# A change to a kernel

A Trainium2 kernel in raw Bass. Each change is traced through the code before it is run; then its result is given, and at the end why.

## The inputs

From the reference program:

~~~python
kernel_name = 'mk_adaln_d1_jaxref_r8_62244c'
_drawn_inputs = setup_inputs
def setup_inputs(seed: int=0):
    np.random.seed(seed)
    _w = jnp.asarray
    def _L0_attn_setup():
        import jax, jax.numpy as jnp
        import numpy as np
        HEADS = 16
        DIM_HEAD = 64
        EPS = 1e-08
        key = jax.random.key(seed)
        ks = jax.random.split(key, 5)
        B, N, D = (2, 256, 128)
        inner = HEADS * DIM_HEAD
        return {'x': jax.random.normal(ks[0], (B, N, D), jnp.float32), 'Wq': jax.random.normal(ks[1], (D, inner), jnp.float32) * D ** (-0.5), 'Wkv': jax.random.normal(ks[2], (D, 2 * inner), jnp.float32) * D ** (-0.5), 'Wo': jax.random.normal(ks[3], (inner, D), jnp.float32) * inner ** (-0.5), 'bo': jax.random.normal(ks[4], (D,), jnp.float32) * 0.02}
    _L0_attn_in = _L0_attn_setup()
    def _L0_ffn_setup():
        import jax, jax.numpy as jnp
        import numpy as np
        BLOCK = 16
        _GRID = jnp.array([0.0, 0.5, 1.0, 1.5, 2.0, 3.0, 4.0, 6.0], dtype=jnp.float32)
        _MID = jnp.array([0.25, 0.75, 1.25, 1.75, 2.5, 3.5, 5.0], dtype=jnp.float32)
        def fp4_quant_dequant(x):
            shape = x.shape
            xb = x.reshape(shape[:-1] + (shape[-1] // BLOCK, BLOCK))
            scale = jnp.max(jnp.abs(xb), axis=-1, keepdims=True) / 6.0
            scale = jnp.maximum(scale, jnp.float32(1e-12))
            xn = xb / scale
            idx = jnp.searchsorted(_MID, jnp.abs(xn))
            q = _GRID[idx] * jnp.sign(xn) * scale
            return q.reshape(shape)
        def fp4_linear(x, w):
            xq = fp4_quant_dequant(x)
            wq = fp4_quant_dequant(w)
            return jnp.einsum('bsk,nk->bsn', xq, wq)
        key = jax.random.key(seed)
        k1, k2, k3, k4 = jax.random.split(key, 4)
        H, I = (128, 352)
        x = jax.random.normal(k1, (4, 512, H), dtype=jnp.float32)
        w_gate = jax.random.normal(k2, (I, H), dtype=jnp.float32) * 0.02
        w_up = jax.random.normal(k3, (I, H), dtype=jnp.float32) * 0.02
        w_down = jax.random.normal(k4, (H, I), dtype=jnp.float32) * 0.02
        return {'x': x, 'w_gate': w_gate, 'w_up': w_up, 'w_down': w_down}
    _L0_ffn_in = _L0_ffn_setup()
    _L0_c = _w((lambda *s: np.random.randn(*s).astype(np.float32) * 0.05)(32, 128))
    _L0_wmod = _w((lambda *s: np.random.randn(*s).astype(np.float32) * 0.05)(128, 6 * 128) * 128 ** (-0.5))
    _d = {'L0_attn_x': _L0_attn_in['x'], 'L0_attn_Wq': _L0_attn_in['Wq'], 'L0_attn_Wkv': _L0_attn_in['Wkv'], 'L0_attn_Wo': _L0_attn_in['Wo'], 'L0_attn_bo': _L0_attn_in['bo'], 'L0_ffn_w_gate': _L0_ffn_in['w_gate'], 'L0_ffn_w_up': _L0_ffn_in['w_up'], 'L0_ffn_w_down': _L0_ffn_in['w_down'], 'L0_c': _L0_c, 'L0_wmod': _L0_wmod}
    _x0 = _d['L0_attn_x']
    _d['L0_attn_x'] = jax.random.normal(jax.random.fold_in(jax.random.key(seed), 1), (32, 256, 128), dtype=_x0.dtype)
    del _x0
    return _d
def setup_inputs(seed=0):
    import zlib
    import numpy as np
    out = dict(_drawn_inputs(seed))
    spreads = {}
    factors = {'L0_attn_bo': 8.0, 'L0_ffn_w_gate': 8.0, 'L0_ffn_w_up': 8.0, 'L0_ffn_w_down': 8.0}
    for name, (base, spread) in spreads.items():
        noise = np.random.default_rng([zlib.crc32(name.encode()), seed]).standard_normal(out[name].shape)
        drawn = base * np.exp(spread * noise) if base else spread * noise
        out[name] = jnp.asarray(drawn.astype(out[name].dtype))
    for name, factor in factors.items():
        out[name] = (out[name] * factor).astype(out[name].dtype)
    return out
~~~

## The kernel

This version passes the check below.

~~~python
from contextlib import ExitStack
import concourse.bass as bass
from concourse import mybir
ALU = mybir.AluOpType
ACT = mybir.ActivationFunctionType
AX = mybir.AxisListType
F32 = mybir.dt.float32
BF16 = mybir.dt.bfloat16
F32R = mybir.dt.float32r
I32 = mybir.dt.int32
P = 128
BLOCK = 16
EXPONENT = 0x7F800000
ROUND = 1.5 * 2.0 ** 22
TIE_DOWN = 1.0 - 2.0 ** -23
MASKED = -1.0e38
SOFTMAX_EPS = 1e-8
LN_EPS = 1e-5
UNITS = 8
class Steps:
    def __init__(self, eng, sem, per_batch=0, batch=0, done=0):
        self.eng, self.sem, self.base, self.count = eng, sem, per_batch * batch, done
    def __call__(self, instruction):
        instruction.then_inc(self.sem, 1)
        self.count += 1
        self.eng.wait_ge(self.sem, self.base + self.count)
def spread(scales, blocks):
    return scales.unsqueeze(2).to_broadcast([P, blocks, BLOCK])
def both_tiles(row):
    return row.unsqueeze(1).to_broadcast([P, 2, P])
def by_block(t, blocks):
    return t[:, 0:blocks * BLOCK].rearrange("p (b k) -> p b k", k=BLOCK)
def quantize_scales(nc, step, src, blocks, amax, scale, inverse):
    step(nc.vector.tensor_reduce(amax[:, 0:blocks], by_block(src, blocks), AX.X, ALU.max, apply_absolute_value=True))
    step(nc.vector.tensor_scalar(scale[:, 0:blocks], amax[:, 0:blocks], 1.0 / 6.0, 1e-12, ALU.mult, ALU.max))
    step(nc.vector.reciprocal(inverse[:, 0:blocks], scale[:, 0:blocks]))
def quantize_magic(nc, step, src, blocks, inverse, y, magic):
    n = blocks * BLOCK
    step(nc.vector.scalar_tensor_tensor(by_block(y, blocks), by_block(src, blocks), TIE_DOWN,
                                        spread(inverse[:, 0:blocks], blocks), ALU.mult, ALU.mult))
    step(nc.vector.tensor_scalar(magic[:, 0:n].bitcast(I32), y[:, 0:n].bitcast(I32), EXPONENT, None, ALU.bitwise_and))
    step(nc.vector.tensor_scalar(magic[:, 0:n], magic[:, 0:n], 1.0, ROUND, ALU.max, ALU.mult))
def quantize_round(eng, step, dst, blocks, scale, y, magic):
    n = blocks * BLOCK
    step(eng.tensor_tensor(y[:, 0:n], y[:, 0:n], magic[:, 0:n], ALU.add))
    step(eng.tensor_tensor(y[:, 0:n], y[:, 0:n], magic[:, 0:n], ALU.subtract))
    step(eng.tensor_tensor(by_block(dst, blocks), by_block(y, blocks), spread(scale[:, 0:blocks], blocks), ALU.mult))
SCALE_STEPS, MAGIC_STEPS, ROUND_STEPS = 3, 3, 3
QUANT_STEPS = SCALE_STEPS + MAGIC_STEPS
LN_STEPS = 4
X1_STEPS = LN_STEPS + 1
def adaln_block(nc, x, w_q, w_kv, w_o, b_o, w_gate, w_up, w_down, cond, w_mod, out):
    B, N, D = x.shape
    INNER = w_q.shape[1]
    I = w_gate.shape[0]
    DH = INNER // (2 * UNITS)
    SCALE = float(DH) ** -0.5
    TILES = N // P
    KCH = [min(P, I - k) for k in range(0, I, P)]
    IP = P * len(KCH)
    assert D == P and TILES == 2 and DH == 64 and I % BLOCK == 0 and INNER == 8 * P
    HALF = INNER // 2
    WB = 2 * len(KCH) * P + I
    x_v = x.rearrange("b (t p) c -> b p t c", p=P)
    out_v = out.rearrange("b (t p) c -> b p t c", p=P)
    with ExitStack() as ctx:
        def sb(name, shape, dt=F32):
            return ctx.enter_context(nc.sbuf_tensor(name, shape, dt))
        def sem(name):
            return ctx.enter_context(nc.semaphore(name))
        wq = sb("wq", [P, INNER])
        wkv = sb("wkv", [P, 2 * INNER])
        wo = sb("wo", [P, UNITS, P])
        wq_r = [sb(f"wq_r{n}", [P, INNER], F32R) for n in range(2)]
        wkv_r = [sb(f"wkv_r{n}", [P, 2 * INNER], F32R) for n in range(2)]
        wgu_r = [sb(f"wgu_r{n}", [P, 2, IP], F32R) for n in range(2)]
        wd_t = sb("wd_t", [P, len(KCH), P])
        ident = sb("ident", [P, P])
        ident_b = sb("ident_b", [P, P], BF16)
        later_b = sb("later_b", [P, P], BF16)
        mod_t = sb("mod_t", [P, 2, B])
        expo = sb("expo", [P, 2])
        ln_eps = sb("ln_eps", [P, 2])
        tick = sb("tick", [P, 1])
        wf = sb("wf", [P, WB])
        wfq = sb("wfq", [P, WB])
        qy_w = sb("qy_w", [P, WB])
        qm_w = sb("qm_w", [P, WB])
        amax_w = sb("amax_w", [P, WB // BLOCK])
        scale_w = sb("scale_w", [P, WB // BLOCK])
        inv_w = sb("inv_w", [P, WB // BLOCK])
        c_in = sb("c_in", [B, P])
        c_act = sb("c_act", [B, P])
        c_t = sb("c_t", [P, B])
        w_mod_s = sb("w_mod_s", [P, 6 * P])
        bo_rows = sb("bo_rows", [B, P])
        mod_r = sb("mod_r", [B, 6, P])
        gates = sb("gates", [B, 4, 2, P])
        rows = sb("rows", [B, 5, P])
        x_in = sb("x_in", [P, 2, P])
        x_res = sb("x_res", [P, 2, P])
        x_gb = sb("x_gb", [P, 2, P])
        mod_a = sb("mod_a", [P, 4, P])
        mod_b = sb("mod_b", [P, P])
        stats1 = sb("stats1", [P, 2, 6])
        mv1 = sb("mv1", [P, 2, 2])
        var1 = sb("var1", [P, 2])
        rstd1 = sb("rstd1", [P, 2])
        stats2 = sb("stats2", [P, 2, 6])
        mv2 = sb("mv2", [P, 2, 2])
        var2 = sb("var2", [P, 2])
        rstd2 = sb("rstd2", [P, 2])
        xn = sb("xn", [P, 2, P])
        h_t = sb("h_t", [P, N])
        h_r = [sb(f"h_r{n}", [P, N], F32R) for n in range(2)]
        qk_parts = sb("qk_parts", [P, 2, 2, 2, N], F32R)
        stack = sb("stack", [P, 4, 2, 3, N], F32R)
        v = sb("v", [P, TILES, INNER])
        neg_max = sb("neg_max", [P, 2, 4])
        den = sb("den", [P, 2, 4])
        den_eps = sb("den_eps", [P, 2, 4])
        r_den = sb("r_den", [P, 2, 4])
        probs = sb("probs", [P, 4, 2, 3 * P])
        probs_t = sb("probs_t", [P, 2, 2, 3 * P])
        o_t = sb("o_t", [P, UNITS, N])
        attn = sb("attn", [P, 2, P])
        x1 = sb("x1", [P, 2, P])
        x1_keep = sb("x1_keep", [P, 2, P])
        xn2 = sb("xn2", [P, 2 * P])
        h2a = sb("h2a", [P, 2 * P])
        h2 = sb("h2", [P, 2 * P])
        xq = sb("xq", [P, 2 * P])
        xq_r = [sb(f"xq_r{n}", [P, N], F32R) for n in range(2)]
        qy = [sb(f"qy{n}", [P, I]) for n in range(3)]
        qm = [sb(f"qm{n}", [P, I]) for n in range(3)]
        amax = [sb(f"amax{n}", [P, I // BLOCK]) for n in range(3)]
        scale = [sb(f"scale{n}", [P, I // BLOCK]) for n in range(3)]
        inverse = [sb(f"inverse{n}", [P, I // BLOCK]) for n in range(3)]
        th = sb("th", [P, 2, I])
        sg = sb("sg", [P, 2, I])
        hh = sb("hh", [P, 2, I])
        hq = sb("hq", [P, 2, IP])
        hq_t = sb("hq_t", [P, 2, IP])
        ffn = sb("ffn", [P, 2, P])
        y_out = sb("y_out", [P, 2, P])
        ps_s = ctx.enter_context(nc.psum_tensor("ps_s", [P, 3, 512], F32))
        ps_t = ctx.enter_context(nc.psum_tensor("ps_t", [P, 2, 512], F32))
        ps_o = ctx.enter_context(nc.psum_tensor("ps_o", [P, 512], F32))
        ps_m = [ctx.enter_context(nc.psum_tensor(f"ps_m{n}", [P, 512], F32)) for n in range(2)]
        def scores_bank(u, h):
            return u % 2 if h == 0 else 2
        mod_rows = nc.dram_tensor("mod_rows", [B, 5, P], F32, kind="Internal").ap()
        attn_w_in = sem("attn_w_in")
        wo_in = sem("wo_in")
        ffn_w_in = sem("ffn_w_in")
        cond_in = sem("cond_in")
        rows_out = sem("rows_out")
        x_loaded = sem("x_loaded")
        res_loaded = sem("res_loaded")
        mod_a_loaded = sem("mod_a_loaded")
        mod_b_loaded = sem("mod_b_loaded")
        stored = sem("stored")
        stacked = [sem(f"stacked{n}") for n in range(2)]
        pool_setup = sem("pool_setup")
        setup_act = sem("setup_act")
        setup_dve = sem("setup_dve")
        setup_pe = sem("setup_pe")
        qk_full = sem("qk_full")
        v_full = sem("v_full")
        xt_full = sem("xt_full")
        s_full = sem("s_full")
        masked = sem("masked")
        pt_full = sem("pt_full")
        o_full = sem("o_full")
        wo_full = sem("wo_full")
        xqt_full = sem("xqt_full")
        gate_full = sem("gate_full")
        up_full = sem("up_full")
        hqt_full = sem("hqt_full")
        down_full = sem("down_full")
        qk_high = sem("qk_high")
        qk_ready = sem("qk_ready")
        v_ready = sem("v_ready")
        ht_ready = sem("ht_ready")
        hr_ready = sem("hr_ready")
        max_ready = sem("max_ready")
        exp_done = sem("exp_done")
        eps_added = sem("eps_added")
        rden_ready = sem("rden_ready")
        probs_ready = sem("probs_ready")
        pt0_ready = sem("pt0_ready")
        pt1_ready = sem("pt1_ready")
        ot_ready = sem("ot_ready")
        wo_scaled = sem("wo_scaled")
        xqt_ready = sem("xqt_ready")
        tanh_ready = sem("tanh_ready")
        gated = sem("gated")
        h_ready = sem("h_ready")
        hqt_ready = sem("hqt_ready")
        down_scaled = sem("down_scaled")
        ln1_steps = sem("ln1_steps")
        ln1_pool = sem("ln1_pool")
        ticks = sem("ticks")
        xn_ready = sem("xn_ready")
        xgb_ready = sem("xgb_ready")
        x1_steps = sem("x1_steps")
        ln2_pool = sem("ln2_pool")
        xn2_ready = sem("xn2_ready")
        h2a_ready = sem("h2a_ready")
        h2_ready = sem("h2_ready")
        kept = sem("kept")
        xq_steps = sem("xq_steps")
        hq_steps = [sem(f"hq_steps{k}") for k in range(2)]
        xq_round = sem("xq_round")
        hq_round = [sem(f"hq_round{k}") for k in range(2)]
        y_ready = sem("y_ready")
        class Has:
            def __init__(self, i):
                known = isinstance(i, int)
                self.attn = not known or 0 <= i < B
                self.next = not known or -1 <= i < B - 1
                self.next2 = not known or -1 <= i < B - 2
                self.prev = not known or 0 <= i - 1 < B
                self.prev2 = not known or 0 <= i - 2 < B
                self.i = i
            def unit(self, u):
                return self.attn if u >= 0 else self.prev
            def after(self, u):
                return not isinstance(self.i, int) or UNITS * self.i + u >= 0
        def iterations(eng, body, last=B - 1):
            for i in range(-1, 3):
                body(i)
            with eng.Fori(3, last) as i:
                body(i)
            for i in range(last, B + 2):
                body(i)
        PLACES = {(u, "a"): ("qk", 0, u + 2) if u < 6 else ("qk", -1, u - 6) for u in range(UNITS)}
        PLACES |= {
            (0, "b"): ("xqt", 2, 0), (0, "c"): ("gate", 2, 0), (1, "b"): ("up", 2, 0), (1, "c"): ("gate", 2, 1),
            (2, "b"): ("up", 2, 1), (3, "b"): ("wo", 1, 0), (3, "c"): ("v", 0, 2), (4, "b"): ("hqt", 2, 0),
            (4, "c"): ("v", 0, 3), (5, "b"): ("xt", -1, 0), (5, "c"): ("hqt", 2, 1), (6, "c"): ("down", 2, 0),
            (7, "b"): ("v", -1, 0), (7, "c"): ("v", -1, 1)}
        assert len(PLACES) % 2 == 0
        def shared_steps(i):
            steps = []
            for at in ([i - 1] if not isinstance(i, int) or i > -1 else []) + [i]:
                for n, place in enumerate(sorted(PLACES)):
                    kind, behind, part = PLACES[place]
                    if not isinstance(at, int) or 0 <= at - behind < B:
                        steps.append((at is i, place, kind, at - behind, part, n % 2))
            found = {}
            for n, (now, place, kind, b, part, bank) in enumerate(steps):
                if now:
                    same = [x for x in steps[:n] if x[5] == bank]
                    found[place] = (kind, b, part, bank, same[-1][2:5] if same else None)
            return found
        UNIT_STACKED = 16 * 6
        STACKED = UNIT_STACKED * UNITS // 2
        PARTS = {"qk": UNITS, "v": 4, "hqt": 2, "wo": 1, "down": 1, "xqt": 1, "xt": 1, "gate": 2, "up": 2}
        READ = {"qk": (qk_ready, UNITS), "v": (v_ready, 4), "hqt": (hqt_ready, 2), "wo": (wo_scaled, 1),
                "down": (down_scaled, 1), "xqt": (xqt_ready, 2), "xt": (ht_ready, 1), "gate": (gated, 2),
                "up": (h_ready, 2)}
        SETUP_CACT = 2
        SETUP_CT = SETUP_CACT + 1
        SETUP_MODT = SETUP_CT + 2
        SETUP_ROWS = SETUP_MODT + 2 + 2 + 2 * 4 + 1
        SETUP_WFQ = SETUP_ROWS + 4 + QUANT_STEPS + ROUND_STEPS
        SETUP_DONE = SETUP_WFQ + 2 * 2 + len(KCH) + 1 + 2 * 2
        POOL_SETUP = 7
        block = ctx.enter_context(nc.Block())
        @block.sync
        def _(sp):
            sp.dma_start(x_in[:, :, :], x_v[0]).then_inc(x_loaded, 16)
            sp.dma_start(c_in[:, :], cond).then_inc(cond_in, 16)
            sp.dma_start(w_mod_s[:, :], w_mod).then_inc(cond_in, 16)
            sp.dma_start(bo_rows[:, :], b_o.partition_broadcast(B)).then_inc(cond_in, 16)
            sp.dma_start(wq[:, :], w_q).then_inc(attn_w_in, 16)
            sp.dma_start(wkv[:, :], w_kv).then_inc(attn_w_in, 16)
            sp.dma_start(wo[:, :, :], w_o.rearrange("(u p) c -> p u c", p=P)).then_inc(wo_in, 16)
            for n, w in enumerate((w_gate, w_up)):
                for k, rows_k in enumerate(KCH):
                    at = (n * len(KCH) + k) * P
                    sp.dma_start(wf[0:rows_k, at:at + P], w[k * P:k * P + rows_k, :]).then_inc(ffn_w_in, 16)
            sp.dma_start(wf[:, WB - I:WB], w_down).then_inc(ffn_w_in, 16)
            sp.wait_ge(setup_dve, SETUP_ROWS)
            sp.dma_start(mod_rows, rows[:, :, :]).then_inc(rows_out, 16)
            sp.wait_ge(rows_out, 16)
            def stack_unit(b, u):
                sp.wait_ge(qk_ready, UNITS * b + u + 1)
                done = stacked[u % 2]
                for h in range(2):
                    src = qk_parts[h * DH:(h + 1) * DH, u % 2].rearrange("p n m j -> p (n m) j").bitcast(F32)
                    top, bottom = (stack[half, u % 4, h].bitcast(F32) for half in (slice(0, DH), slice(DH, P)))
                    sp.dma_start(bottom[:, :, :], src[:, 1:4, :]).then_inc(done, 16)
                    sp.dma_start(top[:, 1:3, :], src[:, 2:4, :]).then_inc(done, 16)
                    sp.dma_start(top[:, 0, :], src[:, 0, :]).then_inc(done, 16)
            def body(i):
                has = Has(i)
                for u in range(UNITS):
                    if u < 6 and has.attn:
                        stack_unit(i, u + 2)
                    if u >= 6 and has.next:
                        stack_unit(i + 1, u - 6)
                    if u == 5 and has.next2:
                        sp.wait_ge(xn_ready, 2 * (i + 2))
                        sp.dma_start(x_in[:, :, :], x_v[i + 2]).then_inc(x_loaded, 16)
                    if u == 5 and has.attn:
                        if has.prev:
                            sp.wait_ge(xgb_ready, i)
                            sp.wait_ge(h2_ready, i)
                        sp.dma_start(x_res[:, :, :], x_v[i]).then_inc(res_loaded, 16)
                        sp.dma_start(mod_a[:, :, :], mod_rows[i, 0:4].partition_broadcast(P)).then_inc(mod_a_loaded, 16)
                    if u == 7 and has.prev2:
                        sp.wait_ge(y_ready, i - 1)
                        sp.dma_start(out_v[i - 2], y_out[:, :, :]).then_inc(stored, 16)
                    if u == 7 and has.prev:
                        if has.prev2:
                            sp.wait_ge(down_scaled, i - 1)
                        sp.dma_start(mod_b[:, :], mod_rows[i - 1, 4].partition_broadcast(P)).then_inc(mod_b_loaded, 16)
            iterations(sp, body, B - 2)
            sp.wait_ge(stored, 16 * B)
        @block.gpsimd
        def _(pool):
            init = Steps(pool, pool_setup)
            init(nc.gpsimd.memset(ident[:, :], 0.0))
            init(nc.gpsimd.memset(later_b[:, :], 0.0))
            init(nc.gpsimd.affine_select(out=ident[:, :], in_=ident[:, :], compare_op=ALU.not_equal, fill=1.0, base=0,
                                         pattern=[[-1, P]], channel_multiplier=1))
            init(nc.gpsimd.tensor_copy(ident_b[:, :], ident[:, :]))
            init(nc.gpsimd.affine_select(out=later_b[:, :], in_=later_b[:, :], compare_op=ALU.is_ge, fill=MASKED, base=0,
                                         pattern=[[-1, P]], channel_multiplier=1))
            init(nc.gpsimd.memset(expo[:, :], -0.5))
            init(nc.gpsimd.memset(ln_eps[:, :], LN_EPS))
            def normalize(b, has, u):
                par = u % 2
                pool.wait_ge(rden_ready, UNITS * b + u + 1)
                for h in range(2):
                    for t in range(2):
                        cols = probs[:, u % 4, h, t * P:(1 + 2 * t) * P]
                        s = 2 * h + t
                        if s == 0:
                            nc.gpsimd.tensor_tensor(cols, cols, r_den[:, par, 0:1].to_broadcast([P, P]), ALU.mult)
                        else:
                            ins = nc.gpsimd.tensor_scalar(cols, cols, r_den[:, par, s:s + 1], 1.0, ALU.mult, ALU.mult)
                    ins.then_inc(probs_ready, 1)
            def rstd(b, steps, stats_ready, counts, mv, var, r):
                pool.wait_ge(stats_ready, counts)
                nc.gpsimd.tensor_tensor(var[:, :], mv[:, :, 1], ln_eps[:, :], ALU.add).then_inc(steps, 1)
                pool.wait_ge(steps, 2 * b + 1)
                nc.gpsimd.tensor_tensor(r[:, :], var[:, :], expo[:, :], ALU.pow).then_inc(steps, 1)
            def body(i):
                has = Has(i)
                for u in range(UNITS):
                    if u == 1 and has.prev:
                        pool.wait_ge(res_loaded, 16 * i)
                        pool.wait_ge(mod_a_loaded, 16 * i)
                        if has.prev2:
                            pool.wait_ge(x1_steps, X1_STEPS * (i - 2) + 1)
                        nc.gpsimd.tensor_tensor(x_gb[:, :, :], x_res[:, :, :], both_tiles(mod_a[:, 1, :]),
                                                ALU.add).then_inc(xgb_ready, 1)
                    if u == 1 and has.next:
                        rstd(i + 1, ln1_pool, ln1_steps, LN_STEPS * (i + 2), mv1, var1, rstd1)
                    if u == 4 and has.prev:
                        rstd(i - 1, ln2_pool, x1_steps, X1_STEPS * i, mv2, var2, rstd2)
                    if u in (2, 3) and has.prev2:
                        round_hidden(i - 2, u - 2)
                    if u == 5 and has.prev:
                        pool.wait_ge(xn2_ready, 2 * i)
                        xn2_v, h2a_v, h2_v = (t[:, :].rearrange("p (t c) -> p t c", t=2) for t in (xn2, h2a, h2))
                        nc.gpsimd.tensor_tensor(h2a_v, xn2_v, both_tiles(mod_a[:, 2, :]), ALU.mult).then_inc(h2a_ready, 1)
                        pool.wait_ge(h2a_ready, i)
                        if has.prev2:
                            pool.wait_ge(xq_steps, QUANT_STEPS * (i - 1))
                        nc.gpsimd.tensor_tensor(h2_v, h2a_v, both_tiles(mod_a[:, 3, :]), ALU.add).then_inc(h2_ready, 1)
                    if u == 7 and has.prev:
                        if has.prev2:
                            pool.wait_ge(y_ready, i - 1)
                        pool.wait_ge(wo_scaled, i)
                        nc.gpsimd.tensor_tensor(x1_keep[:, :, :], attn[:, :, :], x_gb[:, :, :], ALU.add).then_inc(kept, 1)
                        pool.wait_ge(xq_steps, QUANT_STEPS * i)
                        if has.prev2:
                            pool.wait_ge(xqt_full, i - 1)
                        quantize_round(nc.gpsimd, Steps(pool, xq_round, ROUND_STEPS, i - 1), xq, 2 * P // BLOCK, scale[0],
                                       qy[0], qm[0])
                    if has.unit(u - 1):
                        normalize(i, has, u - 1)
            def round_hidden(b, k):
                pool.wait_ge(hq_steps[k], QUANT_STEPS * (b + 1))
                if not isinstance(b, int) or b > 0:
                    pool.wait_ge(hqt_full, 2 * b)
                quantize_round(nc.gpsimd, Steps(pool, hq_round[k], ROUND_STEPS, b), hq[:, k, :], I // BLOCK, scale[k + 1],
                               qy[k + 1], qm[k + 1])
            iterations(pool, body)
        @block.scalar
        def _(act):
            act.wait_ge(cond_in, 48)
            nc.scalar.activation(c_act[:, :], c_in[:, :], ACT.Tanh, scale=0.5).then_inc(setup_act, 1)
            act.wait_ge(setup_dve, SETUP_MODT)
            def body(i):
                has = Has(i)
                shared = shared_steps(i)
                for u in range(UNITS):
                    def shared_reads(u, place):
                        kind, b, k, bank, _ = shared.get((u, place), (None, 0, 0, 0, None))
                        if kind == "qk":
                            act.wait_ge(qk_full, UNITS * b + k + 1)
                            if not isinstance(b, int) or UNITS * b + k >= 2:
                                act.wait_ge(stacked[k % 2], STACKED * b + UNIT_STACKED * (k // 2))
                            nc.scalar.copy(qk_parts[:, k % 2, :, 0, :], ps_m[bank][:, :].rearrange("p (n j) -> p n j", n=2)
                                           ).then_inc(qk_high, 1)
                        elif kind == "v":
                            act.wait_ge(v_full, 4 * b + k + 1)
                            half, t = k // 2, k % 2
                            nc.scalar.copy(v[:, t, half * HALF:(half + 1) * HALF], ps_m[bank][:, :]).then_inc(v_ready, 1)
                        elif kind == "hqt":
                            act.wait_ge(hqt_full, 2 * b + k + 1)
                            nc.scalar.copy(hq_t[:, k, :], ps_m[bank][:, 0:IP]).then_inc(hqt_ready, 1)
                        elif kind == "xt":
                            act.wait_ge(xt_full, b + 1)
                            nc.scalar.activation(h_t[:, :], ps_m[bank][:, 0:N], ACT.Identity, bias=mod_t[:, 0, bass.ds(b, 1)],
                                                 scale=mod_t[:, 1, bass.ds(b, 1)]).then_inc(ht_ready, 1)
                        elif kind == "gate":
                            act.wait_ge(gate_full, 2 * b + k + 1)
                            nc.scalar.activation(th[:, k, :], ps_m[bank][:, 0:I], ACT.Tanh, scale=0.5).then_inc(tanh_ready, 1)
                    shared_reads(u, "a")
                    shared_reads(u, "b")
                    if has.unit(u - 2):
                        act.wait_ge(pt_full, 16 * i + 2 * (u - 2) + 2)
                        nc.scalar.copy(probs_t[:, u % 2, 1, :], ps_t[:, 1, 0:3 * P]).then_inc(pt1_ready, 1)
                    shared_reads(u, "c")
                    if has.attn:
                        par = u % 2
                        for h in range(2):
                            act.wait_ge(masked, 16 * i + 2 * u + h + 1)
                            for t in range(2):
                                if h == 0 and t == 0 and has.after(u - 4):
                                    act.wait_ge(pt_full, 16 * i + 2 * (u - 4) + 2)
                                s = 2 * h + t
                                ins = nc.scalar.activation(
                                    probs[:, u % 4, h, t * P:(1 + 2 * t) * P],
                                    ps_s[:, scores_bank(u, h), t * N:t * N + (1 + t) * P], ACT.Exp,
                                    bias=neg_max[:, par, s:s + 1], accum_out=den[:, par, s:s + 1])
                            ins.then_inc(exp_done, 1)
                    if has.unit(u - 3):
                        act.wait_ge(o_full, UNITS * i + (u - 3) + 1)
                        nc.scalar.copy(o_t[:, (u - 3) % UNITS, :], ps_o[:, 0:N]).then_inc(ot_ready, 1)
            iterations(act, body)
        @block.vector
        def _(dve):
            def split(step, src, parts):
                step(nc.vector.tensor_copy(parts[0], src))
                step(nc.vector.tensor_tensor(parts[1], src, parts[0], ALU.subtract))
            step = Steps(dve, setup_dve)
            dve.wait_ge(setup_act, 1)
            step(nc.vector.scalar_tensor_tensor(c_act[:, :], c_act[:, :], 1.0, c_in[:, :], ALU.add, ALU.mult))
            step(nc.vector.tensor_scalar(c_act[:, :], c_act[:, :], 0.5, None, ALU.mult))
            assert step.count == SETUP_CACT
            dve.wait_ge(setup_pe, 1)
            step(nc.vector.tensor_copy(c_t[:, :], ps_m[0][:, 0:B]))
            assert step.count == SETUP_CT
            dve.wait_ge(setup_pe, 4)
            step(nc.vector.tensor_copy(mod_t[:, 0, :], ps_m[0][:, 0:B]))
            step(nc.vector.tensor_scalar(mod_t[:, 1, :], ps_m[0][:, B:2 * B], 1.0, None, ALU.add))
            assert step.count == SETUP_MODT
            for n in range(2):
                step(nc.vector.tensor_copy(mod_r[:, 3 * n:3 * n + 3, :], ps_t[0:B, n, 0:3 * P]))
            step(nc.vector.tensor_copy(rows[:, 3, :], mod_r[:, 3, :]))
            step(nc.vector.tensor_scalar(rows[:, 2, :], mod_r[:, 4, :], 1.0, None, ALU.add))
            for n, (src, dst) in enumerate(((2, 0), (5, 4))):
                g, sign, mag = mod_r[:, src, :], gates[:, 2 * n, 0, :], gates[:, 2 * n + 1, 0, :]
                step(nc.vector.tensor_scalar(sign, g, 0.0, 2.0, ALU.is_ge, ALU.mult))
                step(nc.vector.scalar_tensor_tensor(mag, g, -1.0, g, ALU.mult, ALU.max))
                step(nc.vector.tensor_scalar(gates[:, 2 * n + 1, 1, :], mag, 0.25, None, ALU.max))
                step(nc.vector.scalar_tensor_tensor(rows[:, dst, :], sign, -1.0, gates[:, 2 * n + 1, 1, :], ALU.add, ALU.mult))
            step(nc.vector.tensor_tensor(rows[:, 1, :], rows[:, 0, :], bo_rows[:, :], ALU.mult))
            assert step.count == SETUP_ROWS
            for n in range(2):
                at = (n * len(KCH) + len(KCH) - 1) * P
                step(nc.vector.memset(wf[KCH[-1]:P, at:at + P], 0.0))
            step(nc.vector.memset(hq[:, 0, I:IP], 0.0))
            step(nc.vector.memset(hq[:, 1, I:IP], 0.0))
            dve.wait_ge(ffn_w_in, 16 * (2 * len(KCH) + 1))
            quantize_scales(nc, step, wf, WB // BLOCK, amax_w, scale_w, inv_w)
            quantize_magic(nc, step, wf, WB // BLOCK, inv_w, qy_w, qm_w)
            quantize_round(nc.vector, step, wfq, WB // BLOCK, scale_w, qy_w, qm_w)
            assert step.count == SETUP_WFQ
            for n in range(3):
                dve.wait_ge(setup_pe, 5 + n)
                if n < 2:
                    split(step, ps_s[:, 1 + n, 0:IP], [w[:, n, :] for w in wgu_r])
                else:
                    for k, rows_k in enumerate(KCH):
                        step(nc.vector.tensor_copy(wd_t[0:rows_k, k, :], ps_t[0:rows_k, 0, k * P:k * P + P]))
            dve.wait_ge(pool_setup, POOL_SETUP)
            dve.wait_ge(attn_w_in, 32)
            step(nc.vector.tensor_scalar(wq[:, :], wq[:, :], SCALE, None, ALU.mult))
            split(step, wq[:, :], [w[:, :] for w in wq_r])
            split(step, wkv[:, :], [w[:, :] for w in wkv_r])
            assert step.count == SETUP_DONE
            def body(i):
                has = Has(i)
                shared = shared_steps(i)
                def shared_reads(u, place):
                    kind, b, k, bank, _ = shared.get((u, place), (None, 0, 0, 0, None))
                    if kind == "qk":
                        dve.wait_ge(qk_high, UNITS * b + k + 1)
                        nc.vector.tensor_tensor(qk_parts[:, k % 2, :, 1, :], ps_m[bank][:, :].rearrange("p (n j) -> p n j", n=2),
                                                qk_parts[:, k % 2, :, 0, :], ALU.subtract).then_inc(qk_ready, 1)
                    elif kind == "xqt":
                        dve.wait_ge(xqt_full, b + 1)
                        split(Steps(dve, xqt_ready, 2, b), ps_m[bank][:, 0:N], [w[:, :] for w in xq_r])
                    elif kind == "gate":
                        dve.wait_ge(tanh_ready, 2 * b + k + 1)
                        nc.vector.scalar_tensor_tensor(sg[:, k, :], th[:, k, :], 1.0, ps_m[bank][:, 0:I], ALU.add,
                                                       ALU.mult).then_inc(gated, 1)
                    elif kind == "up":
                        dve.wait_ge(up_full, 2 * b + k + 1)
                        dve.wait_ge(gated, 2 * b + k + 1)
                        nc.vector.scalar_tensor_tensor(hh[:, k, :], sg[:, k, :], 0.5, ps_m[bank][:, 0:I], ALU.mult,
                                                       ALU.mult).then_inc(h_ready, 1)
                    elif kind == "wo":
                        dve.wait_ge(wo_full, b + 1)
                        dve.wait_ge(mod_a_loaded, 16 * (b + 1))
                        if has.prev2:
                            dve.wait_ge(kept, i - 1)
                        nc.vector.tensor_tensor(attn[:, :, :], ps_m[bank][:, 0:N].rearrange("p (t c) -> p t c", t=2),
                                                both_tiles(mod_a[:, 0, :]), ALU.mult).then_inc(wo_scaled, 1)
                        dve.wait_ge(wo_scaled, b + 1)
                        dve.wait_ge(xgb_ready, b + 1)
                        nc.vector.tensor_tensor(x1[:, :, :], attn[:, :, :], x_gb[:, :, :], ALU.add).then_inc(x1_steps, 1)
                    elif kind == "down":
                        dve.wait_ge(down_full, b + 1)
                        dve.wait_ge(mod_b_loaded, 16 * (b + 1))
                        nc.vector.tensor_tensor(ffn[:, :, :], ps_m[bank][:, 0:N].rearrange("p (t c) -> p t c", t=2),
                                                both_tiles(mod_b[:, :]), ALU.mult).then_inc(down_scaled, 1)
                        dve.wait_ge(down_scaled, b + 1)
                        dve.wait_ge(kept, b + 1)
                        if not isinstance(b, int) or b > 0:
                            dve.wait_ge(stored, 16 * b)
                        nc.vector.tensor_tensor(y_out[:, :, :], ffn[:, :, :], x1_keep[:, :, :], ALU.add).then_inc(y_ready, 1)
                def layer_norm_stats(src, stats, mv, steps, done):
                    for t in range(2):
                        nc.vector.bn_stats(stats[:, t, :], src[:, t, :]).then_inc(steps, 1)
                    dve.wait_ge(steps, done + 2)
                    nc.vector.memset(tick[:, :], 0.0).then_inc(ticks, 1)
                    for t in range(2):
                        nc.vector.bn_aggr(mv[:, t, :], stats[:, t, :]).then_inc(steps, 1)
                def hidden_scales(b, k):
                    dve.wait_ge(h_ready, 2 * b + k + 1)
                    if not isinstance(b, int) or b > 0:
                        dve.wait_ge(hq_round[k], ROUND_STEPS * b)
                    quantize_scales(nc, Steps(dve, hq_steps[k], QUANT_STEPS, b), hh[:, k, :], I // BLOCK, amax[k + 1],
                                    scale[k + 1], inverse[k + 1])
                def hidden_magic(b, k):
                    quantize_magic(nc, Steps(dve, hq_steps[k], QUANT_STEPS, b, SCALE_STEPS), hh[:, k, :], I // BLOCK,
                                   inverse[k + 1], qy[k + 1], qm[k + 1])
                def between(u):
                    if u in (1, 2) and has.prev2:
                        hidden_scales(i - 2, u - 1)
                        hidden_magic(i - 2, u - 1)
                    if u == 0 and has.next:
                        dve.wait_ge(x_loaded, 16 * (i + 2))
                        layer_norm_stats(x_in, stats1, mv1, ln1_steps, LN_STEPS * (i + 1))
                    if u == 4 and has.next:
                        dve.wait_ge(ln1_pool, 2 * (i + 2))
                        for t in range(2):
                            nc.vector.tensor_scalar(xn[:, t, :], x_in[:, t, :], mv1[:, t, 0:1], rstd1[:, t:t + 1],
                                                    ALU.subtract, ALU.mult).then_inc(xn_ready, 1)
                    if u == 3 and has.prev:
                        dve.wait_ge(x1_steps, X1_STEPS * (i - 1) + 1)
                        layer_norm_stats(x1, stats2, mv2, x1_steps, X1_STEPS * (i - 1) + 1)
                    if u == 4 and has.prev:
                        dve.wait_ge(ln2_pool, 2 * i)
                        for t in range(2):
                            nc.vector.tensor_scalar(xn2[:, t * P:t * P + P], x1[:, t, :], mv2[:, t, 0:1], rstd2[:, t:t + 1],
                                                    ALU.subtract, ALU.mult).then_inc(xn2_ready, 1)
                    if u == 6 and has.prev:
                        dve.wait_ge(h2_ready, i)
                        if has.prev2:
                            dve.wait_ge(xq_round, ROUND_STEPS * (i - 1))
                        quantize_scales(nc, Steps(dve, xq_steps, QUANT_STEPS, i - 1), h2, 2 * P // BLOCK, amax[0], scale[0],
                                        inverse[0])
                        quantize_magic(nc, Steps(dve, xq_steps, QUANT_STEPS, i - 1, SCALE_STEPS), h2, 2 * P // BLOCK,
                                       inverse[0], qy[0], qm[0])
                for u in range(UNITS):
                    if has.attn:
                        par = u % 2
                        for h in range(2):
                            dve.wait_ge(s_full, 16 * i + 2 * u + h + 1)
                            nc.vector.tensor_reduce(neg_max[:, par, 2 * h:2 * h + 2],
                                                    ps_s[:, scores_bank(u, h), :].rearrange("p (t j) -> p t j", t=2),
                                                    AX.X, ALU.max, negate=True).then_inc(max_ready, 1)
                            if h == 0:
                                shared_reads(u, "a")
                    else:
                        shared_reads(u, "a")
                    if has.unit(u - 1):
                        par = (u - 1) % 2
                        dve.wait_ge(exp_done, 16 * i + 2 * (u - 1) + 2)
                        nc.vector.tensor_scalar(den_eps[:, par, :], den[:, par, :], SOFTMAX_EPS, None,
                                                ALU.add).then_inc(eps_added, 1)
                        dve.wait_ge(eps_added, UNITS * i + u)
                        nc.vector.reciprocal(r_den[:, par, :], den_eps[:, par, :]).then_inc(rden_ready, 1)
                    shared_reads(u, "b")
                    if has.unit(u - 2):
                        dve.wait_ge(pt_full, 16 * i + 2 * (u - 2) + 1)
                        nc.vector.tensor_copy(probs_t[:, u % 2, 0, :], ps_t[:, 0, 0:3 * P]).then_inc(pt0_ready, 1)
                    shared_reads(u, "c")
                    between(u)
                    if u == 5 and has.next:
                        dve.wait_ge(ht_ready, i + 2)
                        split(Steps(dve, hr_ready, 2, i + 1), h_t[:, :], [w[:, :] for w in h_r])
            iterations(dve, body)
        @block.tensor
        def _(pe):
            def transpose(dst, src, n=P):
                return nc.tensor.transpose(dst, src, ident[0:n, 0:n])
            pe.wait_ge(pool_setup, POOL_SETUP)
            pe.wait_ge(setup_dve, SETUP_CACT)
            transpose(ps_m[0][:, 0:B], c_act[:, :], B).then_inc(setup_pe, 1)
            pe.wait_ge(setup_dve, SETUP_CT)
            for n in range(2):
                nc.tensor.matmul(ps_t[0:B, n, 0:3 * P], c_t[:, :], w_mod_s[:, 3 * n * P:3 * (n + 1) * P],
                                 start=True, stop=True).then_inc(setup_pe, 1)
            for n in range(2):
                mm = nc.tensor.matmul(ps_m[0][:, n * B:(n + 1) * B], w_mod_s[:, n * P:(n + 1) * P], c_t[:, :],
                                      start=True, stop=True)
            mm.then_inc(setup_pe, 1)
            pe.wait_ge(setup_dve, SETUP_WFQ)
            for n in range(2):
                for k in range(len(KCH)):
                    at = (n * len(KCH) + k) * P
                    mm = transpose(ps_s[:, 1 + n, k * P:k * P + P], wfq[:, at:at + P])
                mm.then_inc(setup_pe, 1)
            for k, rows_k in enumerate(KCH):
                at = WB - I + k * P
                mm = transpose(ps_t[0:rows_k, 0, k * P:k * P + P], wfq[:, at:at + rows_k])
            mm.then_inc(setup_pe, 1)
            pe.wait_ge(setup_dve, SETUP_DONE)
            pe.wait_ge(attn_w_in, 32)
            pe.wait_ge(wo_in, 16)
            def matmul_parts(dst, left, right):
                for n, (l, r) in enumerate(((0, 1), (1, 0), (0, 0))):
                    mm = nc.tensor.matmul(dst, left[l], right[r], start=(n == 0), stop=(n == 2))
                return mm
            def shared_step(kind, b, k, bank):
                if kind == "qk":
                    if k == 0:
                        pe.wait_ge(hr_ready, 2 * (b + 1))
                    cols = slice(k * P, (k + 1) * P)
                    matmul_parts(ps_m[bank][:, 0:N], [w[:, cols] for w in wq_r], [h[:, :] for h in h_r])
                    matmul_parts(ps_m[bank][:, N:2 * N], [w[:, cols] for w in wkv_r], [h[:, :] for h in h_r]).then_inc(qk_full, 1)
                elif kind == "v":
                    half, t = k // 2, k % 2
                    at = INNER + half * HALF
                    matmul_parts(ps_m[bank][:, :], [h[:, t * P:(t + 1) * P] for h in h_r],
                                 [w[:, at:at + HALF] for w in wkv_r]).then_inc(v_full, 1)
                elif kind == "xt":
                    pe.wait_ge(xn_ready, 2 * (b + 1))
                    for t in range(2):
                        mm = transpose(ps_m[bank][:, t * P:(t + 1) * P], xn[:, t, :])
                    mm.then_inc(xt_full, 1)
                elif kind == "wo":
                    pe.wait_ge(ot_ready, UNITS * (b + 1))
                    for t in range(2):
                        for u in range(UNITS):
                            mm = nc.tensor.matmul(ps_m[bank][:, t * P:(t + 1) * P], o_t[:, u, t * P:(t + 1) * P], wo[:, u, :],
                                                  start=(u == 0), stop=(u == UNITS - 1))
                    mm.then_inc(wo_full, 1)
                elif kind == "xqt":
                    pe.wait_ge(xq_round, ROUND_STEPS * (b + 1))
                    for t in range(2):
                        mm = transpose(ps_m[bank][:, t * P:(t + 1) * P], xq[:, t * P:(t + 1) * P])
                    mm.then_inc(xqt_full, 1)
                elif kind in ("gate", "up"):
                    n = 0 if kind == "gate" else 1
                    if kind == "gate" and k == 0:
                        pe.wait_ge(xqt_ready, 2 * (b + 1))
                    matmul_parts(ps_m[bank][:, 0:I], [x[:, k * P:(k + 1) * P] for x in xq_r],
                                 [w[:, n, 0:I] for w in wgu_r]).then_inc(up_full if n else gate_full, 1)
                elif kind == "hqt":
                    pe.wait_ge(hq_round[k], ROUND_STEPS * (b + 1))
                    for c in range(len(KCH)):
                        mm = transpose(ps_m[bank][:, c * P:(c + 1) * P], hq[:, k, c * P:(c + 1) * P])
                    mm.then_inc(hqt_full, 1)
                elif kind == "down":
                    pe.wait_ge(hqt_ready, 2 * (b + 1))
                    for t in range(2):
                        for c, rows_c in enumerate(KCH):
                            mm = nc.tensor.matmul(ps_m[bank][:, t * P:(t + 1) * P], hq_t[0:rows_c, t, c * P:(c + 1) * P],
                                                  wd_t[0:rows_c, c, :], start=(c == 0), stop=(c == len(KCH) - 1))
                    mm.then_inc(down_full, 1)
            def body(i):
                has = Has(i)
                shared = shared_steps(i)
                def at_place(u, place):
                    if (u, place) in shared:
                        kind, b, k, bank, before = shared[u, place]
                        if before is not None:
                            ready, per_batch = READ[before[0]]
                            pe.wait_ge(ready, per_batch * before[1] + (before[2] + 1) * per_batch // PARTS[before[0]])
                        shared_step(kind, b, k, bank)
                def scores(u, h):
                    for t in range(2):
                        for part in range(2):
                            mm = nc.tensor.matmul(ps_s[:, scores_bank(u, h), t * N:(t + 1) * N],
                                                  stack[:, u % 4, h, 0, t * P:(t + 1) * P], stack[:, u % 4, h, 2 - part, :],
                                                  start=(t == 0 and part == 0), stop=(part == 1), skip_group_check=True)
                    mm.then_inc(s_full, 1)
                def mask(u, h):
                    pe.wait_ge(max_ready, 16 * i + 2 * u + h + 1)
                    diagonals = ps_s[:, scores_bank(u, h), :].rearrange("p (n j) -> p n j", j=P)[:, 0:4:3, :]
                    nc.tensor.matmul(diagonals, ident_b[:, :], later_b[:, :].unsqueeze(1).to_broadcast([P, 2, P]),
                                     start=False, stop=True, skip_group_check=True).then_inc(masked, 1)
                for u in range(UNITS):
                    par = u % 2
                    at_place(u, "a")
                    if has.attn:
                        pe.wait_ge(stacked[par], STACKED * i + UNIT_STACKED * (u // 2 + 1))
                        scores(u, 0)
                    at_place(u, "b")
                    if has.attn:
                        if has.after(u - 1):
                            pe.wait_ge(exp_done, 16 * i + 2 * (u - 1) + 2)
                        scores(u, 1)
                    if has.unit(u - 2):
                        g = (u - 2) % UNITS
                        for h in range(2):
                            pe.wait_ge(probs_ready, 16 * i + 2 * (u - 2) + h + 1)
                            if has.after(u - 3):
                                pe.wait_ge(pt1_ready if h else pt0_ready, UNITS * i + u - 2)
                            for c in range(3):
                                mm = transpose(ps_t[:, h, c * P:(c + 1) * P], probs[:, g % 4, h, c * P:(c + 1) * P])
                            mm.then_inc(pt_full, 1)
                    at_place(u, "c")
                    if has.attn:
                        mask(u, 0)
                    if has.unit(u - 3):
                        w = (u - 3) % UNITS
                        pe.wait_ge(pt0_ready, UNITS * i + u - 2)
                        pe.wait_ge(pt1_ready, UNITS * i + u - 2)
                        if u >= 3:
                            pe.wait_ge(v_ready, 4 * i + (4 if w >= UNITS // 2 else 2))
                        if has.after(u - 4):
                            pe.wait_ge(ot_ready, UNITS * i + u - 3)
                    for n, (keys, q0) in enumerate(((0, 0), (1, P))):
                        if has.unit(u - 3):
                            for h in range(2):
                                head = (2 * w + h) * DH
                                mm = nc.tensor.matmul(ps_o[h * DH:(h + 1) * DH, q0:N], v[:, keys, head:head + DH],
                                                      probs_t[:, w % 2, h, (0 if n == 0 else N):(N if n == 0 else 3 * P)],
                                                      start=(n == 0), stop=(n == 1), skip_group_check=True)
                        if n == 0 and has.attn:
                            mask(u, 1)
                    if has.unit(u - 3):
                        mm.then_inc(o_full, 1)
            iterations(pe, body)
_INS = ["L0_attn_x", "L0_attn_Wq", "L0_attn_Wkv", "L0_attn_Wo", "L0_attn_bo", "L0_ffn_w_gate", "L0_ffn_w_up",
        "L0_ffn_w_down", "L0_c", "L0_wmod"]
def kernel(**inputs):
    import numpy as np
    import concourse.bacc as bacc
    from concourse.bass_utils import run_bass_kernel_spmd
    nc = bacc.Bacc("TRN2", target_bir_lowering=False, num_devices=1)
    arrays, args = {}, []
    for name in _INS:
        a = np.ascontiguousarray(inputs[name])
        arrays[name] = a
        args.append(nc.dram_tensor(name, a.shape, mybir.dt.from_np(a.dtype), kind="ExternalInput").ap())
    out = nc.dram_tensor("out", arrays["L0_attn_x"].shape, F32, kind="ExternalOutput").ap()
    adaln_block(nc, *args, out)
    result = run_bass_kernel_spmd(nc, [arrays], core_ids=[0])
    return result.results[0]["out"]
~~~

## The check

Each version is built for the chip and then run in the instruction-level simulator with its race detector on. The run must end, and the outputs must be finite and agree with the reference within bounds. A version can fail by a data race, a semaphore race, a deadlock, NaN or inf, wrong values, a read of memory that it has not written, or a refusal by the build. The simulator fills memory that was never written with NaN and refuses most reads of bytes that still belong to an earlier tile.

## Change 1, to the kernel above

~~~diff
--- before.py
+++ after.py
@@ -236,10 +236,10 @@
                 body(i)
         PLACES = {(u, "a"): ("qk", 0, u + 2) if u < 6 else ("qk", -1, u - 6) for u in range(UNITS)}
         PLACES |= {
-            (0, "b"): ("xqt", 2, 0), (0, "c"): ("gate", 2, 0), (1, "b"): ("up", 2, 0), (1, "c"): ("gate", 2, 1),
-            (2, "b"): ("up", 2, 1), (3, "b"): ("wo", 1, 0), (3, "c"): ("v", 0, 2), (4, "b"): ("hqt", 2, 0),
-            (4, "c"): ("v", 0, 3), (5, "b"): ("xt", -1, 0), (5, "c"): ("hqt", 2, 1), (6, "c"): ("down", 2, 0),
-            (7, "b"): ("v", -1, 0), (7, "c"): ("v", -1, 1)}
+            (0, "b"): ("xqt", 2, 0), (0, "c"): ("v", 0, 1), (1, "b"): ("gate", 2, 0), (1, "c"): ("up", 2, 0),
+            (2, "b"): ("gate", 2, 1), (2, "c"): ("up", 2, 1), (3, "b"): ("wo", 1, 0), (3, "c"): ("v", 0, 2),
+            (4, "b"): ("v", 0, 3), (4, "c"): ("xt", -1, 0), (5, "b"): ("hqt", 2, 0), (5, "c"): ("hqt", 2, 1),
+            (6, "c"): ("down", 2, 0), (7, "b"): ("v", -1, 0)}
         assert len(PLACES) % 2 == 0
         def shared_steps(i):
             steps = []
@@ -377,6 +377,7 @@
                             pool.wait_ge(y_ready, i - 1)
                         pool.wait_ge(wo_scaled, i)
                         nc.gpsimd.tensor_tensor(x1_keep[:, :, :], attn[:, :, :], x_gb[:, :, :], ALU.add).then_inc(kept, 1)
+                    if u == 6 and has.prev:
                         pool.wait_ge(xq_steps, QUANT_STEPS * i)
                         if has.prev2:
                             pool.wait_ge(xqt_full, i - 1)
@@ -561,7 +562,7 @@
                     if u == 0 and has.next:
                         dve.wait_ge(x_loaded, 16 * (i + 2))
                         layer_norm_stats(x_in, stats1, mv1, ln1_steps, LN_STEPS * (i + 1))
-                    if u == 4 and has.next:
+                    if u == 3 and has.next:
                         dve.wait_ge(ln1_pool, 2 * (i + 2))
                         for t in range(2):
                             nc.vector.tensor_scalar(xn[:, t, :], x_in[:, t, :], mv1[:, t, 0:1], rstd1[:, t:t + 1],
@@ -574,7 +575,7 @@
                         for t in range(2):
                             nc.vector.tensor_scalar(xn2[:, t * P:t * P + P], x1[:, t, :], mv2[:, t, 0:1], rstd2[:, t:t + 1],
                                                     ALU.subtract, ALU.mult).then_inc(xn2_ready, 1)
-                    if u == 6 and has.prev:
+                    if u == 5 and has.prev:
                         dve.wait_ge(h2_ready, i)
                         if has.prev2:
                             dve.wait_ge(xq_round, ROUND_STEPS * (i - 1))
@@ -607,7 +608,7 @@
                         nc.vector.tensor_copy(probs_t[:, u % 2, 0, :], ps_t[:, 0, 0:3 * P]).then_inc(pt0_ready, 1)
                     shared_reads(u, "c")
                     between(u)
-                    if u == 5 and has.next:
+                    if u == 4 and has.next:
                         dve.wait_ge(ht_ready, i + 2)
                         split(Steps(dve, hr_ready, 2, i + 1), h_t[:, :], [w[:, :] for w in h_r])
             iterations(dve, body)
~~~

### Trace

1. Diff hunks in order, no judgement yet.
 - `PLACES`: v part 1 moves from (7,c) of the iteration before to (0,c). Gate 0/up 0/gate 1/up 1 go to (1,b)/(1,c)/(2,b)/(2,c), v part 3 to (4,b), xt to (4,c), hqt 0 to (5,b). Touches the banks `ps_m[0..1]`.
 - gpsimd: `quantize_round` into `xq` runs at u=6; `kept` stays at u=7.
 - vector: `xn` writes go from u=4 to u=3.
 - vector: `xq_steps` quantization goes from u=6 to u=5.
 - vector: the split of `h_t` into `h_r` goes from u=5 to u=4.

2. Does the table keep its parity and banks? There are 8 "a" places and 14 others, 22 in all, so `assert len(PLACES) % 2 == 0` holds. Sorted banks: 0a 0, 0b 1, 0c 0, 1a 1, 1b 0, 1c 1, 2a 0, 2b 1, 2c 0, 3a 1, 3b 0, 3c 1, 4a 0, 4b 1, 4c 0, 5a 1, 5b 0, 5c 1, 6a 0, 6c 1, 7a 0, 7b 1. PE, ACT and DVE all take `bank` from `shared_steps`, and PE waits on `READ` of the previous user of the bank. The reuse is guarded.

3. Do the v parts stay in count order and clear of old reads? Order is 0 at (7,b), 1 at (0,c), 2 at (3,c), 3 at (4,b), so `v_full` counts match. Batch i's first PV at u=3 needs `v_ready` 4i+2, met by (0,c). Half 0 of the old batch is last read by PV w=3 at u=6, before (7,b). Half 1 is last read by w=7 at u=2 of the next iteration, before (3,c). PE matmuls complete in program order, as the Trainium skill's TensorE page states, so `v_full` covers those reads.

4. FFN chain, iteration i, batch i-2. xqt at (0,b) waits `xq_round`, produced by Pool in iteration i-1 at u=6. Up 0 at (1,c) is read by DVE before `between(1)` runs `hidden_scales`; up 1 at (2,c) likewise before `between(2)`. Pool rounds at u=2 and 3; hqt reads at (5,b) and (5,c) through `hq_round`; down follows at (6,c). No wait points backwards.

5. Does the earlier xq quantization starve? DVE at u=5 waits `h2_ready` i. Pool makes h2 at u=5 before `normalize(…, 4)`, needing `xn2_ready` from DVE u=4. Pool at u=6 waits `xq_steps` 6i, which DVE delivers at u=5. The overwrite of `xq` waits `xqt_full` i-1, a transpose at (0,b) of this iteration. This closes.

6. Earlier xn: `ln1_pool` 2(i+2) comes from Pool at u=1, ahead of DVE u=3. xt on PE at (4,c) waits `xn_ready`. The previous xt read of `xn` fed `ht_ready`, which DVE waited on for the previous split. Ordered.

7. Who still reads `h_r` when the split now writes it? Take i=-1 first: `has.attn` is false and batch -1 has no qk steps; the split writes batch 0's `h_r` and PE's (6,a) waits `hr_ready` 2. No clash.

8. Now i=0. PE's `h_r` readers for batch 0 are qk 0 and 1 at (6,a),(7,a) of i=-1, v 0 at (7,b), then v 1 at (0,c), v 2 at (3,c), v 3 at (4,b), and qk parts u+2 at (u,"a") for u<6. The last is (5,a): qk part 7. DVE at u=4 has consumed only qk part 6 at (4,a). It then reaches `if u == 4 and has.next`, waits `ht_ready` 2, and `split(...)` writes both `h_r` tiles with batch 1.
 `ht_ready` 2 follows ACT's xt read, after PE's xt transposes at (4,c). That covers v 3 and earlier, but (5,a) is issued after (4,c).

9. Does some wait on the PE side close it? For (5,a), the same-bank predecessor is (4,b), so PE waits `v_ready` 4, an ACT increment. `pe.wait_ge(hr_ready, ...)` is taken only for k == 0. Between (4,c) and (5,a), PE waits `max_ready` for unit 4, `pt0_ready`, `pt1_ready`, `v_ready` and `ot_ready`; all DVE increments among them precede the split. Nothing orders qk part 7's matmuls with the DVE write, in either direction. Previously DVE split at u=5, after (5,a)'s `qk_high` wait, which implied the matmuls had finished.

10. Is there a hang before that? DVE's u=4 split needs ACT's (4,c) read, which precedes ACT's unit 4 exps; PE's (4,c) needs `exp_done` of unit 3, `probs_ready` of unit 2 and `ot_ready` of earlier units, none dependent on DVE beyond the split. No cycle appears.

11. Weighing: the run should get through i=-1 and meet unordered PE reads and DVE writes of `h_r` at i=0, units 4 to 5, recurring while `has.next` holds. If DVE gets ahead, part 7 of batch 0 is projected from batch 1's data, giving wrong values as well, but the detector should report the missing order first. The forecast is a data race on `h_r`.

Verdict before the run: it fails with a data race (chance of passing: 3 in 100).

### Result

The version failed with a data race.

~~~text
RaceCondition: Single-core race (core 0)
WRITE(h_r0) without proper synchronization with prior op READ(h_r0) which is PE instruction #154, but this WRITE is only synchronized with PE instructions through #142.
Prior Instruction I-3199 :  PE Matmult out=[dt.float32@ps_m1_set+256:[[512, 128], [1, 256]]] in=[dt.float32r@h_r0_set:[[256, 128], [1, 256]], dt.float32r@wkv_r0_set+896:[[2048, 128], [1, 128]]] start_tensor_calc=False stop_tensor_calc=True tile_size=(128, 128) tile_position=(0, 0)  update:S[qk_full]++1
Current Instruction I-1972 : DVE TensorCopy wait:S[ht_ready]>=2 out=[dt.float32r@h_r0_set:[[256, 128], [1, 256]]] in=[dt.float32@h_t_set:[[256, 128], [1, 256]]]  update:S[hr_ready]++1
~~~

## Trying a fix

Steps 8 and 9 found this: the READ is `qk` part 7 at (5,a) (`wkv_r0` columns from 896), the WRITE the split, ordered only by `ht_ready` >= 2. The repair needs DVE's `qk_high` wait for part 7 first, so the split returns to u=5.

~~~diff
--- before.py
+++ after.py
@@ -609,5 +609,5 @@
                     shared_reads(u, "c")
                     between(u)
-                    if u == 4 and has.next:
+                    if u == 5 and has.next:
                         dve.wait_ge(ht_ready, i + 2)
                         split(Steps(dve, hr_ready, 2, i + 1), h_t[:, :], [w[:, :] for w in h_r])
~~~

At u=5 DVE has waited `qk_high` for part 7, hence `qk_full`, so every read of the old `h_r` is over; PE waits `hr_ready` at (6,a). New is the `xq_steps` quantization ahead of the split: its `h2_ready` wait needs only Pool's u=5 work and DVE's u=4 output, so no cycle shows. The moved places keep their `READ` waits. A hidden second fault is the remaining risk. Chance of passing: 90 in 100.

The patched version failed with a data race.

~~~text
RaceCondition: Single-core race (core 0)
WRITE(x_gb) without proper synchronization with prior op READ(x_gb) which is Pool instruction #83, but this WRITE is only synchronized with Pool instructions through #82.
Prior Instruction I-641 :  PL TensorTensor wait:S[wo_scaled]>=1 out=[dt.float32@x1_keep_set:[[256, 128], [1, 256]]] in=[dt.float32@attn_set:[[256, 128], [1, 256]], dt.float32@x_gb_set:[[256, 128], [1, 256]]] op=AluOpType.add  update:S[kept]++1
Current Instruction I-655 :  PL TensorTensor wait:S[x1_steps]>=1 out=[dt.float32@x_gb_set:[[256, 128], [1, 256]]] in=[dt.float32@x_res_set:[[256, 128], [1, 256]], dt.float32@mod_a_set+128:[[512, 128], [0, 2], [1, 128]]] op=AluOpType.add  update:S[xgb_ready]++1
~~~

### A second try, on top of the first

The run no longer shows the `h_r` race; a fault that it hid now appears. `kept` (Pool #83, `wo_scaled` >= 1, so i=1, u=7) reads `x_gb`. The WRITE (`x1_steps` >= 1) is Pool's next `x_gb` add at i=2, u=1, ordered with Pool only through #82. Before the change `quantize_round` followed `kept`; its `Steps` waits on `xq_round` made Pool wait for work issued after that read. With the round moved to u=6 only the normalizations of units 6, 7 and 0 lie between, and Pool waits on nothing that follows from `kept`; `x1_steps` covers DVE's read alone. The repair needs that completion. At iteration i, u=1, batch i-2 is the last kept, so the count is i-1. A wait beside the `x1_steps` wait, under `has.prev2`, leaves the round at u=6.

~~~diff
--- before.py
+++ after.py
@@ -357,4 +357,5 @@
                         if has.prev2:
                             pool.wait_ge(x1_steps, X1_STEPS * (i - 2) + 1)
+                            pool.wait_ge(kept, i - 1)
                         nc.gpsimd.tensor_tensor(x_gb[:, :, :], x_res[:, :, :], both_tiles(mod_a[:, 1, :]),
                                                 ALU.add).then_inc(xgb_ready, 1)
~~~

The add waits for `kept` i-1, the increment of the read it overwrites. Pool issued that instruction one iteration earlier, so the wait adds no cycle, and the next increment comes after it. The other Pool scratch, `var1`, `var2` and `h2a`, still has the round's waits at u=6 between uses; `attn` and `x1_keep` have their own. A third hidden fault remains possible. Chance of passing: 89 in 100.

The patched version passed the check.

The first run shows the `h_r` race gone, the second that `kept` orders the `x_gb` reuse; not run on a chip. The patch cures both faults and gives up the earlier split.

In try 2, "units 6, 7 and 0 lie between" is wrong: `normalize(i, has, u - 1)` stands last in Pool's body, so unit 0's follows the `x_gb` add. Only units 6 and 7 lie between; its conclusion stands. Its sentence on the other scratch is wrong for the first two reuses of `var1`: `has.prev` is false at i=-1 and i=0, so no round lies between them. There, as later, Pool's `ln1_steps` wait orders the write, because DVE has waited on `ln1_pool` for the previous read before it raises that count.

## Why change 1 failed

A write must be ordered after another engine's earlier reads of the same bytes. The message states it, and the Trainium skill's overview calls unsynchronised concurrent access to the same memory a real hazard. Before the change, DVE's `qk_high` wait at (5,"a") stood ahead of the split at u=5.

The second rule is the check's: issue order within Pool is not completion. A Pool write over bytes that an earlier Pool instruction reads needs a wait that follows from that read's end, or an explicit drain, between the two. Before the change, the `Steps` waits after `kept` gave it.

A chip is exposed to the first fault too: batch 0's part 7 could use batch 1's `h_r`. That corruption was not run. For `x_gb` no such exposure is shown: by the skill's GPSIMD page a core finishes its share of one instruction before it starts the next, and both instructions cover the same partitions. The added `kept` wait therefore meets the check's rule; it is not shown to mend a fault on a chip.

The trace in hindsight. The forecast was right, and by the true cause. Steps 8 and 9 decided it. The result settles the racing pair, the batch (`ht_ready` 2, so i=0) and bank 1 for (5,a). What the trace missed is the second fault: step 1 notes that `kept` stays at u=7, and step 5 follows the moved round for starvation and for `xq`, but no step asks which waits `kept` loses when the round no longer comes after it. The pass of the patched version supports steps 2 to 6 on the new places and the earlier xn and xq work, in the simulator only and with the added `kept` wait.

To carry over. When a write into a reused operand tile is moved earlier in a software-pipelined loop, list the last reader from the previous batch by its place in the other engine's order, and check that a wait already passed covers that reader rather than only the ones before it. When a block with waits is moved, check also which earlier instructions those waits had covered.
